# A change to a kernel

A Trainium2 kernel in raw Bass. Each change is traced through the code before it is run; then its result is given, and at the end why.

## The inputs

From the reference program:

~~~python
kernel_name = 'mk_cond_seq_d4_seqx_r8_f13a5c'
~~~

The reference program's inputs, by name, type and shape:

~~~text
x: float32 [2, 512, 144]
cond_1152: float32 [2, 144]
L0_cond_Wq: float32 [144, 144]
L0_cond_Wk: float32 [144, 144]
L0_cond_Wv: float32 [144, 144]
L0_cond_Wp: float32 [144, 144]
L0_cond_bp: float32 [144]
L0_cond_W1: float32 [144, 576]
L0_cond_b1: float32 [576]
L0_cond_W2: float32 [576, 144]
L0_cond_b2: float32 [144]
L0_cond_Wa: float32 [144, 864]
L0_cond_ba: float32 [864]
L1_cond_w_qkv: float32 [144, 432]
L1_cond_b_qkv: float32 [432]
L1_cond_w_proj: float32 [144, 144]
L1_cond_b_proj: float32 [144]
L1_cond_w_fc1: float32 [144, 576]
L1_cond_b_fc1: float32 [576]
L1_cond_w_fc2: float32 [576, 144]
L1_cond_b_fc2: float32 [144]
L1_cond_w_ada: float32 [144, 864]
L1_cond_b_ada: float32 [864]
L2_cond_W_qkv: float32 [144, 432]
L2_cond_b_qkv: float32 [432]
L2_cond_W_proj: float32 [144, 144]
L2_cond_b_proj: float32 [144]
L2_cond_W_fc1: float32 [144, 576]
L2_cond_b_fc1: float32 [576]
L2_cond_W_fc2: float32 [576, 144]
L2_cond_b_fc2: float32 [144]
L2_cond_W_ada: float32 [144, 864]
L2_cond_b_ada: float32 [864]
L3_cond_ln1_w: float32 [144]
L3_cond_ln1_b: float32 [144]
L3_cond_wq: float32 [144, 144]
L3_cond_wk: float32 [144, 144]
L3_cond_wv: float32 [144, 144]
L3_cond_wo: float32 [144, 144]
L3_cond_wo_b: float32 [144]
L3_cond_ln2_w: float32 [144]
L3_cond_ln2_b: float32 [144]
L3_cond_fc1_w: float32 [144, 576]
L3_cond_fc1_b: float32 [576]
L3_cond_fc2_w: float32 [576, 144]
L3_cond_fc2_b: float32 [144]
L3_cond_ada_w: float32 [144, 864]
L3_cond_ada_b: float32 [864]
~~~

## The kernel

This version passes the check below. Parts that the changes do not touch are left out, as marked.

~~~python
from contextlib import ExitStack
import concourse.bass as bass
from concourse import mybir
F32 = mybir.dt.float32
F32R = mybir.dt.float32r
BF16 = mybir.dt.bfloat16
ACT = mybir.ActivationFunctionType
ALU = mybir.AluOpType
AX_X = mybir.AxisListType.X
P = 128
LAYERS = 4
B, T, D = 2, 512, 144
HEADS = 16
HD = D // HEADS
HID = 4 * D
TT = T // P
QUAD = 4
GROUPS = HEADS // QUAD
DREM = D - P
REM = 3 * DREM + 2
SROWS = 3 * HD
MROW = SROWS
PADD = 32
SUM = 2 * HD
HT = -(-HID // P)
HLAST = HID - (HT - 1) * P
LEAD = 5
UNITS = [(l, b, g) for l in range(LAYERS) for b in range(B) for g in range(GROUPS)]
QUARTERS = TT * len(UNITS)
EPS = (1e-6, 1e-6, 1e-6, 1e-5)
MLP_FUNC = (ACT.Silu, ACT.Gelu_apprx_tanh, ACT.Gelu_apprx_tanh, ACT.Gelu)
NEG = -1e30
NC = 8
SCALE = HD ** -0.5
class Step:
    def __init__(self, kind, a, bj, n, l=0, b=0, half=0, side=0, gp=0, gg=0, p=0, u=0, t=0, e=None, m=None):
        self.kind, self.a, self.bj, self.n = kind, a, bj, n
        self.l, self.b, self.half = l, b, half
        self.side, self.gp, self.gg, self.p = side, gp, gg, p
        self.u, self.t, self.e, self.m = u, t, e, m
def make_plan():
    plan = []
    jobs = {"a": 0, "b": 0}
    made = {}
    def add(kind, a=0, bb=0, **k):
        plan.append(Step(kind, jobs["a"], jobs["b"], made.get(kind, 0), **k))
        jobs["a"] += a
        jobs["b"] += bb
        made[kind] = made.get(kind, 0) + 1
    def chain(l, b):
        at = {0: [("copy", dict(b=b, gg=1)), ("norm", dict(b=b, gg=1, p=0)), ("norm", dict(b=b, gg=1, p=1))],
              1: [("norm", dict(b=b, gg=1, p=2)), ("norm", dict(b=b, gg=1, p=3))],
              2: [("proj", dict(a=1, l=l, b=b))],
              4: [("spread", dict(bb=2, l=l, b=b, half=1))],
              5: [("w1", dict(bb=HT, l=l, b=b))],
              6: [("w2", dict(a=1, l=l, b=b))]}
        if l + 1 < LAYERS:
            at.update(entry(l + 1, b))
        return at
    def entry(l, b):
        return {8: [("spread", dict(bb=2, l=l, b=b, half=0))],
                9: [("qk", dict(a=1, l=l, b=b, side=1, gp=0))],
                10: [("qk", dict(a=1, l=l, b=b, side=0, gp=0))],
                11: [("v", dict(bb=2, l=l, b=b)), ("qk", dict(a=1, l=l, b=b, side=1, gp=1))],
                12: [("qk", dict(a=1, l=l, b=b, side=0, gp=1))]}
    add("stats", b=0)
    for steps in entry(0, 0).values():
        for kind, k in steps:
            add(kind, **k)
    dense = {2: [("stats", dict(b=1))]}
    for k, v in entry(0, 1).items():
        dense.setdefault(k - 4, []).extend(v)
    for l in range(LAYERS):
        for b in range(B):
            own = 4 * GROUPS * (B * l + b)
            dense.setdefault(own + 8, []).extend(
                [("copy", dict(b=b, gg=0)), ("norm", dict(b=b, gg=0, p=0))])
            for p in (1, 2, 3):
                dense.setdefault(own + 8 + p, []).append(("norm", dict(b=b, gg=0, p=p)))
            for k, v in chain(l, b).items():
                dense.setdefault(own + 16 + k, []).extend(v)
    for t in range(-LEAD, max(max(dense) + 1, QUARTERS + 1)):
        if t >= -1 and t % TT == TT - 1 and t < QUARTERS - 1:
            add("shift", a=1, u=(t + 1) // TT)
        e = t if 0 <= t < QUARTERS else None
        m = t + LEAD if t + LEAD < QUARTERS else None
        if e is not None or m is not None or t == QUARTERS:
            add("attend", a=0 if m is None else 2, bb=0 if e is None else QUAD, t=t, e=e, m=m)
        for kind, k in dense.get(t, []):
            add(kind, **k)
    return plan
def span(l, tile):
    return P * tile if l == 0 else 0
def program(nc, A, out):
    plan = make_plan()
    ctx = ExitStack()
    with ctx:
        def sb(name, shape, dt=F32):
            return ctx.enter_context(nc.sbuf_tensor(name, shape, dt))
        def sem(name):
            return ctx.enter_context(nc.semaphore(name))
        X = sb("X", [P, B * TT, D])
        w_qk = sb("w_qk", [P, 2, 2, GROUPS, P])
        r_qk = sb("r_qk", [REM, 2, 2, GROUPS, P], F32R)
        raw_qk = sb("raw_qk", [P, 2 * D])
        w_v = sb("w_v", [P, LAYERS, D])
        w_1 = sb("w_1", [P, LAYERS, HID])
        NR = 3 * D + HID
        raw_r = sb("raw_r", [REM, NR])
        r_mu = sb("r_mu", [REM, NR])
        r_vw = sb("r_vw", [REM, LAYERS, D + HID], F32R)
        w_2 = sb("w_2", [P, LAYERS, HT, D])
        w_p = sb("w_p", [P, LAYERS, 2, D])
        cT = sb("cT", [P, B])
# ... lines 115 to 120 left out
        modr = sb("modr", [REM, LAYERS, 4, B])
# ... lines 122 to 124 left out
        consts = sb("consts", [P, NC])
        kones = sb("kones", [REM, PADD - SROWS])
        ident = sb("ident", [P, P])
        identb = sb("identb", [P, P], BF16)
        maskS = sb("maskS", [P, P], BF16)
        maskT = sb("maskT", [P, P], BF16)
        half = sb("half", [P, TT])
        Qs = sb("Qs", [P, B, GROUPS, T], F32R)
        Ks = sb("Ks", [P, B, GROUPS, T], F32R)
        V = sb("V", [P, B, TT, HEADS, PADD])
        probs = sb("probs", [P, 2 * QUAD, T])
        ada = probs[:, :, :].rearrange("p a b -> p (a b)")[:, 0:LAYERS * 6 * D].rearrange(
            "p (l n) -> p l n", l=LAYERS)
# ... lines 138 to 146 left out
        st = sb("st", [P, TT, 6])
        mv = sb("mv", [P, TT, 2])
        ve = sb("ve", [P, TT])
        rstd = sb("rstd", [P, TT])
        XE = 180
        xe = sb("xe", [P, TT, XE])
        hmain = sb("hmain", [P, T])
        yrem = sb("yrem", [REM, T])
        hrnd = sb("hrnd", [REM, T])
        hrem = sb("hrem", [REM, T], F32R)
        hid = sb("hid", [P, HT, T])
        N3 = 4 * 3 * DREM
# ... lines 159 to 161 left out
        ringA = ctx.enter_context(nc.psum_tensor("ringA", [P, 2, 2, T], F32))
        ringB = ctx.enter_context(nc.psum_tensor("ringB", [P, 3, T], F32))
        ctxP = ctx.enter_context(nc.psum_tensor("ctxP", [P, T], F32))
        def gate_out(l, h, b):
            bank, at = divmod((l * 2 + h) * B + b, 3)
            where = (ringA[:, 1, 0, :], ringA[:, 1, 1, :], ringB[:, 0, :], ringB[:, 1, :], ringB[:, 2, :],
                     ctxP[:, :])[bank]
            return where[:, at * D:(at + 1) * D]
        small_in = sem("small_in")
        x_in = sem("x_in")
        w_in = [sem(f"w_in{l}") for l in range(LAYERS)]
        ada_in = sem("ada_in")
        cleared = sem("cleared")
        consts_ok = sem("consts_ok")
        pool_ops = sem("pool_ops")
# ... lines 177 to 182 left out
        w_ok = sem("w_ok")
        a_ready, a_free = sem("a_ready"), sem("a_free")
        b_ready, b_free = sem("b_ready"), sem("b_free")
        rounded = sem("rounded")
        mrow_ok = sem("mrow_ok")
        pv_done = sem("pv_done")
        ctx_free = sem("ctx_free")
        norm_ok = sem("norm_ok")
        stats_ok = sem("stats_ok")
        xhat_ok = sem("xhat_ok")
        hrem_ok = sem("hrem_ok")
        x_done = sem("x_done")
        stored = sem("stored")
        exps_before = {}
        for s in plan:
            if s.kind == "attend" and s.e is not None:
                exps_before[s.e] = s.bj + QUAD
        shift_job = {s.u: s.a for s in plan if s.kind == "shift"}
        qk_job = {(s.l, s.b, s.side, s.gp): s for s in plan if s.kind == "qk"}
        v_job = {(s.l, s.b): s for s in plan if s.kind == "v"}
        ln_job = {(s.l, s.b, s.half): s for s in plan if s.kind == "spread"}
        w1_job = {(s.l, s.b): s for s in plan if s.kind == "w1"}
        qk_steps = [s for s in plan if s.kind == "qk"]
        ln_steps = [s for s in plan if s.kind == "spread"]
        n_w = [0] * LAYERS
        n_small = [0]
        block = ctx.enter_context(nc.Block())
        def load(eng, semaphore, dst, src, counter, i=0):
            eng.dma_start(dst, src).then_inc(semaphore, 16)
            counter[i] += 16
        n_ada = [0]
        def load_layer(eng, l):
            if l > 0:
                eng.wait_ge(w_ok, l)
            load(eng, w_in[l], raw_qk[:, :], A["w_main"][l, :, 0:2 * D], n_w, l)
            load(eng, w_in[l], raw_r[:, :], A["w_rem"][l], n_w, l)
            load(eng, w_in[l], w_v[:, l, :], A["w_main"][l, :, 2 * D:3 * D], n_w, l)
            load(eng, w_in[l], w_1[:, l, :], A["w_main"][l, :, 3 * D:NR], n_w, l)
            load(eng, w_in[l], w_p[:, l, :, :], A["w_p"][l], n_w, l)
            load(eng, w_in[l], w_2[:, l, :, :], A["w_2"][l], n_w, l)
        @block.sync
        def _(sp):
            x_v = A["x"].rearrange("b (t p) d -> p (b t) d", p=P)
            sp.dma_start(X[:, :, :], x_v).then_inc(x_in, 16)
            load_layer(sp, 0)
            load(sp, ada_in, ada, A["ada_main"], n_ada)
            load(sp, ada_in, adar, A["ada_rem"], n_ada)
            load(sp, ada_in, ada3, A["ada3_main"], n_ada)
            load(sp, ada_in, adar3, A["ada3_rem"], n_ada)
            for l in range(1, LAYERS):
                load_layer(sp, l)
            out_v = out.rearrange("b (t p) d -> p (b t) d", p=P)
            for b in range(B):
                sp.wait_ge(x_done, b + 1)
                sp.dma_start(out_v[:, b * TT:(b + 1) * TT, :], X[:, b * TT:(b + 1) * TT, :]).then_inc(stored, 16)
            sp.wait_ge(stored, 16 * B)
        @block.scalar
        def _(act):
# ... lines 241 to 251 left out
            for s in plan:
# ... lines 253 to 265 left out
                elif s.kind == "spread":
                    v0 = 2 * s.half
                    if s.n == 0:
                        act.wait_ge(mod_ok, 1)
                    act.wait_ge(b_ready, s.bj + 1)
                    nc.scalar.activation(hmain[:, :], ringB[:, s.bj % 3, :], ACT.Identity,
                                         scale=mod[:, s.l, v0 + 1, s.b:s.b + 1],
                                         bias=mod[:, s.l, v0, s.b:s.b + 1]).then_inc(b_free, 1)
                    act.wait_ge(b_ready, s.bj + 2)
                    if s.n >= 1:
                        act.wait_ge(hrem_ok, s.n)
                    nc.scalar.activation(yrem[:, :], ringB[0:REM, (s.bj + 1) % 3, :], ACT.Identity,
                                         scale=modr[:, s.l, v0 + 1, s.b:s.b + 1],
                                         bias=modr[:, s.l, v0, s.b:s.b + 1]).then_inc(b_free, 1)
                elif s.kind == "qk":
                    act.wait_ge(a_ready, s.a + 1)
                    if s.n >= 1:
                        act.wait_ge(a_free, qk_steps[s.n - 1].a + 1)
                    nc.scalar.activation(part[:, :, :], ringA[:, s.a % 2, :, :], ACT.Copy).then_inc(rounded, 1)
                elif s.kind == "v":
                    for i in range(2):
                        job = s.bj + i
                        act.wait_ge(b_ready, job + 1)
                        if s.n == 0 and i == 0:
                            act.wait_ge(cleared, 1)
# ... lines 291 to 307 left out
        def _(pool):
            done = [0]
            def then(ins):
                done[0] += 1
                return ins.then_inc(pool_ops, 1)
            def settled():
                pool.wait_ge(pool_ops, done[0])
# ... lines 315 to 336 left out
            settled()
            nc.gpsimd.memset(mrow[:, :, :], 0.0).then_inc(cleared, 1)
            def stack_weights(l):
                pool.wait_ge(w_in[l], n_w[l])
                if l == 0:
                    pool.wait_ge(small_in, n_small[0])
                if l >= 2:
                    pool.wait_ge(a_ready, qk_job[l - 2, B - 1, 0, 1].a + 1)
                settled()
                then(nc.gpsimd.tensor_copy(r_mu[:, :].bitcast(F32R), raw_r[:, :]))
                settled()
                then(nc.gpsimd.tensor_scalar(r_mu[:, :], r_mu[:, :], consts[0:REM, 3:4], None, ALU.mult))
                settled()
                then(nc.gpsimd.tensor_tensor(r_vw[:, l, :], raw_r[:, 2 * D:NR], r_mu[:, 2 * D:NR], ALU.add))
                then(nc.gpsimd.tensor_tensor(raw_r[:, 0:2 * D], raw_r[:, 0:2 * D], r_mu[:, 0:2 * D], ALU.add))
                settled()
                for i in range(2):
                    for dst, raw in ((w_qk, raw_qk), (r_qk, raw_r)):
                        to = dst[:, l % 2, i].rearrange("p g (j c) -> p (g j) c", c=PADD)
                        frm = raw[:, i * D:(i + 1) * D].rearrange("p (h d) -> p h d", d=HD)
                        for r in range(3):
                            then(nc.gpsimd.tensor_copy(to[:, :, r * HD:(r + 1) * HD], frm))
                        pad = to[:, :, SROWS:PADD]
                        if dst is r_qk and i == 1:
                            ones = kones[:, :].rearrange("p (a c) -> p a c", a=1).broadcast_to(
                                [REM, HEADS, PADD - SROWS])
                            then(nc.gpsimd.tensor_copy(pad, ones))
                        elif dst is r_qk:
                            then(nc.gpsimd.memset(pad.bitcast(F32), 0.0))
                        else:
                            then(nc.gpsimd.memset(pad, 0.0))
                settled()
                nc.gpsimd.tensor_copy(half[:, 0:1], half[:, 1:2]).then_inc(w_ok, 1)
            stack_weights(0)
            for s in plan:
                if s.kind == "spread":
                    pool.wait_ge(stats_ok, s.n + 1)
                    settled()
                    then(nc.gpsimd.tensor_scalar(ve[:, :], mv[:, :, 1], EPS[s.l], None, ALU.add))
                    settled()
                    then(nc.gpsimd.tensor_tensor(rstd[:, :], ve[:, :], half[:, :], ALU.pow))
                    settled()
                    if s.n >= 1:
                        pool.wait_ge(b_ready, ln_steps[s.n - 1].bj + 2)
                    for tt in range(TT):
                        x = X[:, s.b * TT + tt, :]
                        then(nc.gpsimd.tensor_scalar(xe[:, tt, 0:P], x[:, 0:P], mv[:, tt, 0:1],
                                                     rstd[:, tt:tt + 1], ALU.subtract, ALU.mult))
                        rep = x[:, P:D].rearrange("p (a c) -> p a c", a=1).broadcast_to([P, 3, DREM])
                        then(nc.gpsimd.tensor_scalar(
                            xe[:, tt, P:P + 3 * DREM].rearrange("p (a c) -> p a c", a=3), rep,
                            mv[:, tt, 0:1], rstd[:, tt:tt + 1], ALU.subtract, ALU.mult))
                    settled()
                    nc.gpsimd.tensor_copy(ve[:, 0:1], ve[:, 1:2]).then_inc(xhat_ok, 1)
                    pool.wait_ge(b_free, s.bj + 2)
                    then(nc.gpsimd.tensor_copy(hrnd[:, :].bitcast(F32R), yrem[:, :]))
                    settled()
                    then(nc.gpsimd.tensor_scalar(hrnd[:, :], hrnd[:, :], consts[0:REM, 2:3], None, ALU.mult))
                    settled()
                    nc.gpsimd.tensor_tensor(hrem[:, :], yrem[:, :], hrnd[:, :], ALU.add).then_inc(hrem_ok, 1)
                    if s.n == 0:
                        stack_weights(1)
                    elif s.b == B - 1 and s.half == 1 and s.l < LAYERS - 2:
                        stack_weights(s.l + 2)
        @block.vector
        def _(dve):
            done = [0]
            def then(ins):
                done[0] += 1
                return ins.then_inc(dve_ops, 1)
            def settled():
                dve.wait_ge(dve_ops, done[0])
            dve.wait_ge(silu_c, 2)
            dve.wait_ge(small_in, n_small[0])
            then(nc.vector.tensor_scalar(sR[:, :], sR[:, :], consts[:, 4:5], consts[:, 5:6], ALU.mult, ALU.add))
            settled()
# ... lines 413 to 415 left out
            settled()
            dve.wait_ge(silu_b, 1)
            dve.wait_ge(mod_mm, LAYERS)
            src = ringA[:, 0, 0, 0:LAYERS * 4 * B].rearrange("p (l v b) -> p l v b", l=LAYERS, v=4)
            srcr = ringA[0:3 * DREM, 0, 1, 0:LAYERS * 4 * B].rearrange("p (l v b) -> p l v b", l=LAYERS, v=4)
# ... lines 421 to 435 left out
            for l in range(LAYERS):
                for h in range(2):
                    for b in range(B):
                        cp = nc.vector.tensor_copy(gate[:, l, h, b, :], gate_out(l, h, b))
                        if (l, h, b) == (LAYERS - 1, 1, B - 1):
                            cp.then_inc(mod_ok, 1)
                        else:
                            then(cp)
            dve.wait_ge(mod_ok, 2)
            settled()
            stats_made = [0]
            def stats(b):
                if stats_made[0]:
                    dve.wait_ge(xhat_ok, stats_made[0])
                stats_made[0] += 1
                for tt in range(TT):
                    then(nc.vector.bn_stats(st[:, tt, :], X[:, b * TT + tt, :]))
                settled()
                for tt in range(TT):
                    cp = nc.vector.bn_aggr(mv[:, tt, :], st[:, tt, :])
                    if tt == TT - 1:
                        cp.then_inc(stats_ok, 1)
                    else:
                        then(cp)
            def residual(s, h, last_use):
                dve.wait_ge(a_ready, s.a + 1)
                prod = ringA[:, s.a % 2, :, 0:2 * D]
                for k in range(2):
                    g = gate[:, s.l, h, s.b, :].rearrange("p (a d) -> p a d", a=1).broadcast_to([P, 2, D])
                    ins = nc.vector.tensor_tensor(tmp[:, 2 * k:2 * k + 2, :],
                                                  prod[:, k, :].rearrange("p (a d) -> p a d", d=D), g, ALU.mult)
                    if k == 1:
                        ins.then_inc(a_free, 1)
                    else:
                        then(ins)
                dve.wait_ge(a_free, s.a + 1)
                settled()
                xs = X[:, s.b * TT:(s.b + 1) * TT, :]
                add = nc.vector.tensor_tensor(xs, xs, tmp[:, :, :], ALU.add)
                if last_use:
                    add.then_inc(x_done, 1)
                else:
                    then(add)
                    settled()
                    stats(s.b)
            copies = 0
            for s in plan:
                if s.kind == "stats":
                    dve.wait_ge(x_in, 16)
                    stats(s.b)
                elif s.kind == "attend" and s.m is not None:
                    l, b, g = UNITS[s.m // TT]
                    qt = s.m % TT
                    n = P * (qt + 1) if l == 0 else T
                    if s.m == 0:
                        dve.wait_ge(cleared, 1)
                    for jj in range(2):
                        dve.wait_ge(a_ready, s.a + jj + 1)
                        if qt == 0 and jj == 0:
                            settled()
                            if s.m >= TT:
                                dve.wait_ge(mrow_ok, s.m // TT)
                        nc.vector.reduce_max(mx[:, qt, 2 * jj:2 * jj + 2], ringA[:, (s.a + jj) % 2, :, 0:n],
                                             AX_X).then_inc(a_free, 1)
                    if qt == TT - 1:
                        dve.wait_ge(a_free, s.a + 2)
                        if s.m // TT >= 1:
                            dve.wait_ge(a_ready, shift_job[s.m // TT - 1] + 1)
                        cols = mrow[:, :, :].rearrange("p t (j c) -> p t j c", c=PADD)
                        then(nc.vector.tensor_scalar(cols[:, :, :, MROW], mx[:, :, :], -1.0, None, ALU.mult))
                        settled()
                        nc.vector.scalar_tensor_tensor(out=cols[:, :, :, MROW + 1], in0=mx[:, :, :], scalar=-1.0,
                                                       in1=cols[:, :, :, MROW], op0=ALU.mult,
                                                       op1=ALU.subtract).then_inc(mrow_ok, 1)
                elif s.kind == "shift":
                    l, b, g = UNITS[s.u]
                    dve.wait_ge(a_ready, s.a + 1)
                    nc.vector.tensor_tensor(Qs[:, b, g, :], ringA[:, s.a % 2, 0, :], Qs[:, b, g, :].bitcast(F32),
                                            ALU.add).then_inc(a_free, 1)
                elif s.kind == "qk":
                    dve.wait_ge(rounded, s.n + 1)
                    dst = (Ks if s.side else Qs)[:, s.b, 2 * s.gp:2 * s.gp + 2, :]
                    nc.vector.scalar_tensor_tensor(out=dst, in0=part[:, :, :].bitcast(F32),
                                                   scalar=consts[:, s.side:s.side + 1],
                                                   in1=ringA[:, s.a % 2, :, :], op0=ALU.mult,
                                                   op1=ALU.add).then_inc(a_free, 1)
                elif s.kind == "copy":
                    dve.wait_ge(pv_done, 8 * (copies + 1))
                    settled()
                    if copies:
# ... lines 526 to 545 left out
        def _(pe):
            def mm(out_, lhsT, rhs, start, stop):
                return nc.tensor.matmul(out_, lhsT, rhs, start=start, stop=stop)
# ... lines 549 to 551 left out
            VARS = (0, 1, 3, 4)
# ... lines 553 to 575 left out
            def claim_a(job):
                if job >= 2:
                    pe.wait_ge(a_free, job - 1)
            def claim_b(job):
                if job >= 3:
                    pe.wait_ge(b_free, job - 2)
            def weights(s):
                pe.wait_ge(w_ok, s.l + 1)
                pe.wait_ge(w_in[s.l], n_w[s.l])
            for s in plan:
                if s.kind == "shift":
                    claim_a(s.a)
                    pe.wait_ge(mrow_ok, s.u + 1)
                    for qt in range(TT):
                        last = mm(ringA[:, s.a % 2, 0, qt * P:(qt + 1) * P], mrow[:, qt, :], identb[:, :], True, True)
                    last.then_inc(a_ready, 1)
                elif s.kind == "attend":
                    def score_t(j):
                        l, b, g = UNITS[s.e // TT]
                        kt = s.e % TT
                        job = s.bj + j
                        rows = slice(PADD * j, PADD * j + MROW + 2)
                        q0 = span(l, kt)
                        base = min(q0, T - 2 * P)
                        claim_b(job)
                        if kt == 0 and j == 0:
                            pe.wait_ge(a_free, shift_job[s.e // TT] + 1)
                        last = mm(ringB[:, job % 3, 0:T - base], Ks[rows, b, g, kt * P:(kt + 1) * P],
                                  Qs[rows, b, g, base:T], True, l > 0)
                        if l == 0:
                            last = mm(ringB[:, job % 3, q0 - base:q0 - base + P], identb[:, :], maskT[:, :],
                                      False, True)
                        last.then_inc(b_ready, 1)
                    def score(jj):
                        l, b, g = UNITS[s.m // TT]
                        qt = s.m % TT
                        job = s.a + jj
                        n = max(P * (qt + 1), 2 * P) if l == 0 else T
                        claim_a(job)
                        if qt == 0 and jj == 0:
                            pe.wait_ge(a_free, max(qk_job[l, b, 0, g // 2].a, qk_job[l, b, 1, g // 2].a) + 1)
                        for i in range(2):
                            j = 2 * jj + i
                            rows = slice(PADD * j, PADD * j + SROWS)
                            last = mm(ringA[:, job % 2, i, 0:n], Qs[rows, b, g, qt * P:(qt + 1) * P],
                                      Ks[rows, b, g, 0:n], True, l > 0)
                            if l == 0:
                                last = mm(ringA[:, job % 2, i, qt * P:(qt + 1) * P], identb[:, :], maskS[:, :],
                                          False, True)
                        last.then_inc(a_ready, 1)
                    def weigh():
                        e = s.t - 1
# ... lines 628 to 670 left out
                elif s.kind == "qk":
# ... lines 672 to 676 left out
                    for i in range(2):
                        g = 2 * s.gp + i
                        mm(ringA[:, s.a % 2, i, :], w_qk[:, s.l % 2, s.side, g, :], hmain[:, :], True, False)
                        last = mm(ringA[:, s.a % 2, i, :], r_qk[:, s.l % 2, s.side, g, :], hrem[:, :], False, True)
                    last.then_inc(a_ready, 1)
                elif s.kind == "v":
                    for i in range(2):
                        claim_b(s.bj + i)
                        for k in range(2):
                            tt = 2 * i + k
                            o = ringB[:, (s.bj + i) % 3, k * D:(k + 1) * D]
                            mm(o, hmain[:, tt * P:(tt + 1) * P], w_v[:, s.l, :], True, False)
                            last = mm(o, hrem[:, tt * P:(tt + 1) * P], r_vw[:, s.l, 0:D], False, True)
                        last.then_inc(b_ready, 1)
                elif s.kind == "w1":
                    ln = ln_job[s.l, s.b, 1]
                    weights(s)
                    pe.wait_ge(b_free, ln.bj + 1)
                    pe.wait_ge(hrem_ok, ln.n + 1)
                    for m in range(HT):
                        rows = P if m < HT - 1 else HLAST
                        claim_b(s.bj + m)
                        o = ringB[0:rows, (s.bj + m) % 3, :]
                        mm(o, w_1[:, s.l, m * P:m * P + rows], hmain[:, :], True, False)
                        last = mm(o, r_vw[:, s.l, D + m * P:D + m * P + rows], hrem[:, :], False, True)
                        last.then_inc(b_ready, 1)
                elif s.kind == "w2":
                    claim_a(s.a)
                    pe.wait_ge(b_free, w1_job[s.l, s.b].bj + HT)
                    for tt in range(TT):
                        o = ringA[:, s.a % 2, tt // 2, (tt % 2) * D:(tt % 2 + 1) * D]
# ... lines 708 to 712 left out
def kernel(**inputs):
# ... lines 714 to 716 left out
    I = {name: np.asarray(a) for name, a in inputs.items()}
# ... lines 718 to 721 left out
    w1 = [I["L0_cond_W1"], I["L1_cond_w_fc1"], I["L2_cond_W_fc1"], I["L3_cond_fc1_w"]]
    b1 = [I["L0_cond_b1"], I["L1_cond_b_fc1"], I["L2_cond_b_fc1"], I["L3_cond_fc1_b"]]
    w2 = [I["L0_cond_W2"], I["L1_cond_w_fc2"], I["L2_cond_W_fc2"], I["L3_cond_fc2_w"]]
# ... lines 725 to 731 left out
    w_main = np.stack([a[0:P] for a in all1])
    w_rem = np.stack([np.concatenate([a[P:D]] * 3 + [v[None]] * 2, 0) for a, v in zip(all1, bias1)])
# ... lines 734 to 754 left out
    consts = np.zeros((P, NC), np.float32)
# ... lines 756 to 770 left out
    for name, a in {"x": I["x"], "c_main": I["cond_1152"].T[0:P], "c_rem": c_rem, "ln_main": ln[0:P],
# ... lines 772 to 777 left out
        args[name] = nc.dram_tensor(f"in_{name}", a.shape, mybir.dt.from_np(a.dtype), kind="ExternalInput").ap()
    out = nc.dram_tensor("out_x", (B, T, D), F32, kind="ExternalOutput").ap()
# ... lines 780 to 782 left out
~~~

## The check

Each version is built for the chip and then run in the instruction-level simulator with its race detector on. The run must end, and the outputs must be finite and agree with the reference within bounds. A version can fail by a data race, a semaphore race, a deadlock, NaN or inf, wrong values, a read of memory that it has not written, or a refusal by the build. The simulator fills memory that was never written with NaN and refuses most reads of bytes that still belong to an earlier tile.

## Change 1, to the kernel above

~~~diff
--- before.py
+++ after.py
@@ -33,11 +33,13 @@
 NC = 8
 SCALE = HD ** -0.5
 class Step:
-    def __init__(self, kind, a, bj, n, l=0, b=0, half=0, side=0, gp=0, gg=0, p=0, u=0, t=0, e=None, m=None):
+    def __init__(self, kind, a, bj, n, l=0, b=0, half=0, side=0, gp=0, gg=0, p=0, u=0, t=0, e=None, m=None,
+                 norm=None):
         self.kind, self.a, self.bj, self.n = kind, a, bj, n
         self.l, self.b, self.half = l, b, half
         self.side, self.gp, self.gg, self.p = side, gp, gg, p
         self.u, self.t, self.e, self.m = u, t, e, m
+        self.norm = norm
 def make_plan():
     plan = []
     jobs = {"a": 0, "b": 0}
@@ -51,18 +53,18 @@
         at = {0: [("copy", dict(b=b, gg=1)), ("norm", dict(b=b, gg=1, p=0)), ("norm", dict(b=b, gg=1, p=1))],
               1: [("norm", dict(b=b, gg=1, p=2)), ("norm", dict(b=b, gg=1, p=3))],
               2: [("proj", dict(a=1, l=l, b=b))],
-              4: [("spread", dict(bb=2, l=l, b=b, half=1))],
-              5: [("w1", dict(bb=HT, l=l, b=b))],
-              6: [("w2", dict(a=1, l=l, b=b))]}
+              3: [("spread", dict(bb=2, l=l, b=b, half=1))],
+              4: [("w1", dict(bb=HT, l=l, b=b))],
+              5: [("w2", dict(a=1, l=l, b=b))]}
         if l + 1 < LAYERS:
             at.update(entry(l + 1, b))
         return at
     def entry(l, b):
-        return {8: [("spread", dict(bb=2, l=l, b=b, half=0))],
-                9: [("qk", dict(a=1, l=l, b=b, side=1, gp=0))],
-                10: [("qk", dict(a=1, l=l, b=b, side=0, gp=0))],
-                11: [("v", dict(bb=2, l=l, b=b)), ("qk", dict(a=1, l=l, b=b, side=1, gp=1))],
-                12: [("qk", dict(a=1, l=l, b=b, side=0, gp=1))]}
+        return {6: [("spread", dict(bb=2, l=l, b=b, half=0))],
+                7: [("qk", dict(a=1, l=l, b=b, side=1, gp=0))],
+                8: [("qk", dict(a=1, l=l, b=b, side=0, gp=0))],
+                10: [("v", dict(bb=2, l=l, b=b)), ("qk", dict(a=1, l=l, b=b, side=1, gp=1))],
+                11: [("qk", dict(a=1, l=l, b=b, side=0, gp=1))]}
     add("stats", b=0)
     for steps in entry(0, 0).values():
         for kind, k in steps:
@@ -84,8 +86,10 @@
             add("shift", a=1, u=(t + 1) // TT)
         e = t if 0 <= t < QUARTERS else None
         m = t + LEAD if t + LEAD < QUARTERS else None
+        spread = [k for kind, k in dense.get(t, []) if kind == "spread"]
         if e is not None or m is not None or t == QUARTERS:
-            add("attend", a=0 if m is None else 2, bb=0 if e is None else QUAD, t=t, e=e, m=m)
+            add("attend", a=0 if m is None else 2, bb=0 if e is None else QUAD, t=t, e=e, m=m,
+                norm=spread[0] if spread and m is not None else None)
         for kind, k in dense.get(t, []):
             add(kind, **k)
     return plan
@@ -104,11 +108,11 @@
         r_qk = sb("r_qk", [REM, 2, 2, GROUPS, P], F32R)
         raw_qk = sb("raw_qk", [P, 2 * D])
         w_v = sb("w_v", [P, LAYERS, D])
-        w_1 = sb("w_1", [P, LAYERS, HID])
+        w_1 = sb("w_1", [P, 2, HID])
         NR = 3 * D + HID
         raw_r = sb("raw_r", [REM, NR])
         r_mu = sb("r_mu", [REM, NR])
-        r_vw = sb("r_vw", [REM, LAYERS, D + HID], F32R)
+        r_vw = sb("r_vw", [REM, 2, D + HID], F32R)
         w_2 = sb("w_2", [P, LAYERS, HT, D])
         w_p = sb("w_p", [P, LAYERS, 2, D])
         cT = sb("cT", [P, B])
@@ -131,6 +135,8 @@
         half = sb("half", [P, TT])
         Qs = sb("Qs", [P, B, GROUPS, T], F32R)
         Ks = sb("Ks", [P, B, GROUPS, T], F32R)
+        Qz = sb("Qz", [P, 2, QUAD, T], F32R)
+        Kz = sb("Kz", [P, 2, QUAD, T], F32R)
         V = sb("V", [P, B, TT, HEADS, PADD])
         probs = sb("probs", [P, 2 * QUAD, T])
         ada = probs[:, :, :].rearrange("p a b -> p (a b)")[:, 0:LAYERS * 6 * D].rearrange(
@@ -152,7 +158,7 @@
         xe = sb("xe", [P, TT, XE])
         hmain = sb("hmain", [P, T])
         yrem = sb("yrem", [REM, T])
-        hrnd = sb("hrnd", [REM, T])
+        hrnd = sb("hrnd", [REM, T], F32R)
         hrem = sb("hrem", [REM, T], F32R)
         hid = sb("hid", [P, HT, T])
         N3 = 4 * 3 * DREM
@@ -170,6 +176,7 @@
         small_in = sem("small_in")
         x_in = sem("x_in")
         w_in = [sem(f"w_in{l}") for l in range(LAYERS)]
+        raw_in = sem("raw_in")
         ada_in = sem("ada_in")
         cleared = sem("cleared")
         consts_ok = sem("consts_ok")
@@ -184,11 +191,15 @@
         a_ready, a_free = sem("a_ready"), sem("a_free")
         b_ready, b_free = sem("b_ready"), sem("b_free")
         rounded = sem("rounded")
+        apart_zero = sem("apart_zero")
+        qz_in = [sem(f"qz_in{i}") for i in range(2)]
+        kz_in = [sem(f"kz_in{i}") for i in range(2)]
         mrow_ok = sem("mrow_ok")
         pv_done = sem("pv_done")
         ctx_free = sem("ctx_free")
         norm_ok = sem("norm_ok")
         stats_ok = sem("stats_ok")
+        rstd_ok = sem("rstd_ok")
         xhat_ok = sem("xhat_ok")
         hrem_ok = sem("hrem_ok")
         x_done = sem("x_done")
@@ -197,6 +208,7 @@
         for s in plan:
             if s.kind == "attend" and s.e is not None:
                 exps_before[s.e] = s.bj + QUAD
+        attend_m = {s.m: s for s in plan if s.kind == "attend" and s.m is not None}
         shift_job = {s.u: s.a for s in plan if s.kind == "shift"}
         qk_job = {(s.l, s.b, s.side, s.gp): s for s in plan if s.kind == "qk"}
         v_job = {(s.l, s.b): s for s in plan if s.kind == "v"}
@@ -205,32 +217,65 @@
         qk_steps = [s for s in plan if s.kind == "qk"]
         ln_steps = [s for s in plan if s.kind == "spread"]
         n_w = [0] * LAYERS
+        n_raw = [0] * LAYERS
         n_small = [0]
         block = ctx.enter_context(nc.Block())
         def load(eng, semaphore, dst, src, counter, i=0):
             eng.dma_start(dst, src).then_inc(semaphore, 16)
             counter[i] += 16
         n_ada = [0]
-        def load_layer(eng, l):
+        def load_raw(eng, l):
             if l > 0:
                 eng.wait_ge(w_ok, l)
-            load(eng, w_in[l], raw_qk[:, :], A["w_main"][l, :, 0:2 * D], n_w, l)
-            load(eng, w_in[l], raw_r[:, :], A["w_rem"][l], n_w, l)
+            load(eng, raw_in, raw_qk[:, :], A["w_main"][l, :, 0:2 * D], n_raw, l)
+            load(eng, raw_in, raw_r[:, :], A["w_rem"][l], n_raw, l)
+        def load_w1(eng, l):
+            if l >= 2:
+                eng.wait_ge(b_ready, w1_job[l - 2, B - 1].bj + HT)
+            load(eng, w_in[l], w_1[:, l % 2, :], A["w_main"][l, :, 3 * D:NR], n_w, l)
+        def load_rest(eng, l):
             load(eng, w_in[l], w_v[:, l, :], A["w_main"][l, :, 2 * D:3 * D], n_w, l)
-            load(eng, w_in[l], w_1[:, l, :], A["w_main"][l, :, 3 * D:NR], n_w, l)
             load(eng, w_in[l], w_p[:, l, :, :], A["w_p"][l], n_w, l)
             load(eng, w_in[l], w_2[:, l, :, :], A["w_2"][l], n_w, l)
         @block.sync
         def _(sp):
             x_v = A["x"].rearrange("b (t p) d -> p (b t) d", p=P)
             sp.dma_start(X[:, :, :], x_v).then_inc(x_in, 16)
-            load_layer(sp, 0)
+            load_raw(sp, 0)
+            load_rest(sp, 0)
+            load_w1(sp, 0)
             load(sp, ada_in, ada, A["ada_main"], n_ada)
             load(sp, ada_in, adar, A["ada_rem"], n_ada)
             load(sp, ada_in, ada3, A["ada3_main"], n_ada)
             load(sp, ada_in, adar3, A["ada3_rem"], n_ada)
+            load_raw(sp, 1)
+            load_w1(sp, 1)
             for l in range(1, LAYERS):
-                load_layer(sp, l)
+                load_rest(sp, l)
+            def apart(what, u):
+                l, b, g = UNITS[u]
+                src, dst, sems, side = (Qs, Qz, qz_in, 0) if what == "q" else (Ks, Kz, kz_in, 1)
+                sp.wait_ge(a_free, qk_job[l, b, side, g // 2].a + 1)
+                if u < 2:
+                    sp.wait_ge(apart_zero, 1)
+                elif what == "q":
+                    sp.wait_ge(a_ready, attend_m[4 * (u - 2) + 3].a + 2)
+                else:
+                    sp.wait_ge(b_ready, exps_before[4 * (u - 2) + 3])
+                for j in range(QUAD):
+                    rows = slice(PADD * j, PADD * (j + 1))
+                    sp.dma_start(dst[rows, u % 2, j, :].bitcast(F32),
+                                 src[rows, b, g, :].bitcast(F32)).then_inc(sems[u % 2], 16)
+            apart("q", 0)
+            for u in range(len(UNITS)):
+                apart("k", u)
+                if u + 1 < len(UNITS):
+                    apart("q", u + 1)
+                for l in range(2, LAYERS):
+                    if u == B * GROUPS * (l - 2) + 2:
+                        load_raw(sp, l)
+                    if u == B * GROUPS * (l - 1) + 2:
+                        load_w1(sp, l)
             out_v = out.rearrange("b (t p) d -> p (b t) d", p=P)
             for b in range(B):
                 sp.wait_ge(x_done, b + 1)
@@ -274,9 +319,11 @@
                     act.wait_ge(b_ready, s.bj + 2)
                     if s.n >= 1:
                         act.wait_ge(hrem_ok, s.n)
-                    nc.scalar.activation(yrem[:, :], ringB[0:REM, (s.bj + 1) % 3, :], ACT.Identity,
-                                         scale=modr[:, s.l, v0 + 1, s.b:s.b + 1],
-                                         bias=modr[:, s.l, v0, s.b:s.b + 1]).then_inc(b_free, 1)
+                    for to in (yrem, hrnd):
+                        last = nc.scalar.activation(to[:, :], ringB[0:REM, (s.bj + 1) % 3, :], ACT.Identity,
+                                                    scale=modr[:, s.l, v0 + 1, s.b:s.b + 1],
+                                                    bias=modr[:, s.l, v0, s.b:s.b + 1])
+                    last.then_inc(b_free, 1)
                 elif s.kind == "qk":
                     act.wait_ge(a_ready, s.a + 1)
                     if s.n >= 1:
@@ -337,17 +384,18 @@
             settled()
             nc.gpsimd.memset(mrow[:, :, :], 0.0).then_inc(cleared, 1)
             def stack_weights(l):
-                pool.wait_ge(w_in[l], n_w[l])
+                pool.wait_ge(raw_in, 32 * (l + 1))
                 if l == 0:
                     pool.wait_ge(small_in, n_small[0])
                 if l >= 2:
                     pool.wait_ge(a_ready, qk_job[l - 2, B - 1, 0, 1].a + 1)
+                    pool.wait_ge(b_ready, w1_job[l - 2, B - 1].bj + HT)
                 settled()
                 then(nc.gpsimd.tensor_copy(r_mu[:, :].bitcast(F32R), raw_r[:, :]))
                 settled()
                 then(nc.gpsimd.tensor_scalar(r_mu[:, :], r_mu[:, :], consts[0:REM, 3:4], None, ALU.mult))
                 settled()
-                then(nc.gpsimd.tensor_tensor(r_vw[:, l, :], raw_r[:, 2 * D:NR], r_mu[:, 2 * D:NR], ALU.add))
+                then(nc.gpsimd.tensor_tensor(r_vw[:, l % 2, :], raw_r[:, 2 * D:NR], r_mu[:, 2 * D:NR], ALU.add))
                 then(nc.gpsimd.tensor_tensor(raw_r[:, 0:2 * D], raw_r[:, 0:2 * D], r_mu[:, 0:2 * D], ALU.add))
                 settled()
                 for i in range(2):
@@ -371,29 +419,9 @@
             for s in plan:
                 if s.kind == "spread":
                     pool.wait_ge(stats_ok, s.n + 1)
-                    settled()
-                    then(nc.gpsimd.tensor_scalar(ve[:, :], mv[:, :, 1], EPS[s.l], None, ALU.add))
-                    settled()
-                    then(nc.gpsimd.tensor_tensor(rstd[:, :], ve[:, :], half[:, :], ALU.pow))
-                    settled()
                     if s.n >= 1:
-                        pool.wait_ge(b_ready, ln_steps[s.n - 1].bj + 2)
-                    for tt in range(TT):
-                        x = X[:, s.b * TT + tt, :]
-                        then(nc.gpsimd.tensor_scalar(xe[:, tt, 0:P], x[:, 0:P], mv[:, tt, 0:1],
-                                                     rstd[:, tt:tt + 1], ALU.subtract, ALU.mult))
-                        rep = x[:, P:D].rearrange("p (a c) -> p a c", a=1).broadcast_to([P, 3, DREM])
-                        then(nc.gpsimd.tensor_scalar(
-                            xe[:, tt, P:P + 3 * DREM].rearrange("p (a c) -> p a c", a=3), rep,
-                            mv[:, tt, 0:1], rstd[:, tt:tt + 1], ALU.subtract, ALU.mult))
-                    settled()
-                    nc.gpsimd.tensor_copy(ve[:, 0:1], ve[:, 1:2]).then_inc(xhat_ok, 1)
-                    pool.wait_ge(b_free, s.bj + 2)
-                    then(nc.gpsimd.tensor_copy(hrnd[:, :].bitcast(F32R), yrem[:, :]))
-                    settled()
-                    then(nc.gpsimd.tensor_scalar(hrnd[:, :], hrnd[:, :], consts[0:REM, 2:3], None, ALU.mult))
-                    settled()
-                    nc.gpsimd.tensor_tensor(hrem[:, :], yrem[:, :], hrnd[:, :], ALU.add).then_inc(hrem_ok, 1)
+                        pool.wait_ge(xhat_ok, s.n)
+                    nc.gpsimd.tensor_tensor(rstd[:, :], ve[:, :], half[:, :], ALU.pow).then_inc(rstd_ok, 1)
                     if s.n == 0:
                         stack_weights(1)
                     elif s.b == B - 1 and s.half == 1 and s.l < LAYERS - 2:
@@ -406,6 +434,8 @@
                 return ins.then_inc(dve_ops, 1)
             def settled():
                 dve.wait_ge(dve_ops, done[0])
+            then(nc.vector.memset(Qz[:, :, :, :].bitcast(F32), 0.0))
+            nc.vector.memset(Kz[:, :, :, :].bitcast(F32), 0.0).then_inc(apart_zero, 1)
             dve.wait_ge(silu_c, 2)
             dve.wait_ge(small_in, n_small[0])
             then(nc.vector.tensor_scalar(sR[:, :], sR[:, :], consts[:, 4:5], consts[:, 5:6], ALU.mult, ALU.add))
@@ -443,20 +473,29 @@
                             then(cp)
             dve.wait_ge(mod_ok, 2)
             settled()
-            stats_made = [0]
-            def stats(b):
-                if stats_made[0]:
-                    dve.wait_ge(xhat_ok, stats_made[0])
-                stats_made[0] += 1
+            def stats(b, l):
                 for tt in range(TT):
                     then(nc.vector.bn_stats(st[:, tt, :], X[:, b * TT + tt, :]))
                 settled()
                 for tt in range(TT):
-                    cp = nc.vector.bn_aggr(mv[:, tt, :], st[:, tt, :])
-                    if tt == TT - 1:
-                        cp.then_inc(stats_ok, 1)
-                    else:
-                        then(cp)
+                    then(nc.vector.bn_aggr(mv[:, tt, :], st[:, tt, :]))
+                settled()
+                nc.vector.tensor_scalar(ve[:, :], mv[:, :, 1], EPS[l], None, ALU.add).then_inc(stats_ok, 1)
+            def normalise(s):
+                dve.wait_ge(rstd_ok, s.n + 1)
+                if s.n >= 1:
+                    dve.wait_ge(b_ready, ln_steps[s.n - 1].bj + 2)
+                for tt in range(TT):
+                    x = X[:, s.b * TT + tt, :]
+                    then(nc.vector.tensor_scalar(xe[:, tt, 0:P], x[:, 0:P], mv[:, tt, 0:1],
+                                                 rstd[:, tt:tt + 1], ALU.subtract, ALU.mult))
+                    rep = x[:, P:D].rearrange("p (a c) -> p a c", a=1).broadcast_to([P, 3, DREM])
+                    last = nc.vector.tensor_scalar(
+                        xe[:, tt, P:P + 3 * DREM].rearrange("p (a c) -> p a c", a=3), rep,
+                        mv[:, tt, 0:1], rstd[:, tt:tt + 1], ALU.subtract, ALU.mult)
+                    if tt < TT - 1:
+                        then(last)
+                last.then_inc(xhat_ok, 1)
             def residual(s, h, last_use):
                 dve.wait_ge(a_ready, s.a + 1)
                 prod = ringA[:, s.a % 2, :, 0:2 * D]
@@ -477,12 +516,14 @@
                 else:
                     then(add)
                     settled()
-                    stats(s.b)
+                    stats(s.b, s.l + h)
+            normed = {ln_job[s.norm["l"], s.norm["b"], s.norm["half"]].n
+                      for s in plan if s.kind == "attend" and s.norm}
             copies = 0
             for s in plan:
                 if s.kind == "stats":
                     dve.wait_ge(x_in, 16)
-                    stats(s.b)
+                    stats(s.b, 0)
                 elif s.kind == "attend" and s.m is not None:
                     l, b, g = UNITS[s.m // TT]
                     qt = s.m % TT
@@ -497,6 +538,8 @@
                                 dve.wait_ge(mrow_ok, s.m // TT)
                         nc.vector.reduce_max(mx[:, qt, 2 * jj:2 * jj + 2], ringA[:, (s.a + jj) % 2, :, 0:n],
                                              AX_X).then_inc(a_free, 1)
+                        if jj == 0 and s.norm:
+                            normalise(ln_job[s.norm["l"], s.norm["b"], s.norm["half"]])
                     if qt == TT - 1:
                         dve.wait_ge(a_free, s.a + 2)
                         if s.m // TT >= 1:
@@ -512,6 +555,13 @@
                     dve.wait_ge(a_ready, s.a + 1)
                     nc.vector.tensor_tensor(Qs[:, b, g, :], ringA[:, s.a % 2, 0, :], Qs[:, b, g, :].bitcast(F32),
                                             ALU.add).then_inc(a_free, 1)
+                elif s.kind == "spread":
+                    if s.n not in normed:
+                        normalise(s)
+                    dve.wait_ge(b_free, s.bj + 2)
+                    nc.vector.scalar_tensor_tensor(out=hrem[:, :], in0=hrnd[:, :].bitcast(F32),
+                                                   scalar=consts[0:REM, 2:3], in1=yrem[:, :],
+                                                   op0=ALU.mult, op1=ALU.add).then_inc(hrem_ok, 1)
                 elif s.kind == "qk":
                     dve.wait_ge(rounded, s.n + 1)
                     dst = (Ks if s.side else Qs)[:, s.b, 2 * s.gp:2 * s.gp + 2, :]
@@ -594,14 +644,15 @@
                         l, b, g = UNITS[s.e // TT]
                         kt = s.e % TT
                         job = s.bj + j
-                        rows = slice(PADD * j, PADD * j + MROW + 2)
+                        unit = s.e // TT
                         q0 = span(l, kt)
                         base = min(q0, T - 2 * P)
                         claim_b(job)
                         if kt == 0 and j == 0:
-                            pe.wait_ge(a_free, shift_job[s.e // TT] + 1)
-                        last = mm(ringB[:, job % 3, 0:T - base], Ks[rows, b, g, kt * P:(kt + 1) * P],
-                                  Qs[rows, b, g, base:T], True, l > 0)
+                            pe.wait_ge(a_free, shift_job[unit] + 1)
+                            pe.wait_ge(kz_in[unit % 2], 16 * QUAD * (unit // 2 + 1))
+                        last = mm(ringB[:, job % 3, 0:T - base], Kz[:, unit % 2, j, kt * P:(kt + 1) * P],
+                                  Qs[:, b, g, base:T], True, l > 0)
                         if l == 0:
                             last = mm(ringB[:, job % 3, q0 - base:q0 - base + P], identb[:, :], maskT[:, :],
                                       False, True)
@@ -609,16 +660,17 @@
                     def score(jj):
                         l, b, g = UNITS[s.m // TT]
                         qt = s.m % TT
+                        unit = s.m // TT
                         job = s.a + jj
                         n = max(P * (qt + 1), 2 * P) if l == 0 else T
                         claim_a(job)
                         if qt == 0 and jj == 0:
                             pe.wait_ge(a_free, max(qk_job[l, b, 0, g // 2].a, qk_job[l, b, 1, g // 2].a) + 1)
+                            pe.wait_ge(qz_in[unit % 2], 16 * QUAD * (unit // 2 + 1))
                         for i in range(2):
                             j = 2 * jj + i
-                            rows = slice(PADD * j, PADD * j + SROWS)
-                            last = mm(ringA[:, job % 2, i, 0:n], Qs[rows, b, g, qt * P:(qt + 1) * P],
-                                      Ks[rows, b, g, 0:n], True, l > 0)
+                            last = mm(ringA[:, job % 2, i, 0:n], Qz[:, unit % 2, j, qt * P:(qt + 1) * P],
+                                      Ks[:, b, g, 0:n], True, l > 0)
                             if l == 0:
                                 last = mm(ringA[:, job % 2, i, qt * P:(qt + 1) * P], identb[:, :], maskS[:, :],
                                           False, True)
@@ -686,7 +738,7 @@
                             tt = 2 * i + k
                             o = ringB[:, (s.bj + i) % 3, k * D:(k + 1) * D]
                             mm(o, hmain[:, tt * P:(tt + 1) * P], w_v[:, s.l, :], True, False)
-                            last = mm(o, hrem[:, tt * P:(tt + 1) * P], r_vw[:, s.l, 0:D], False, True)
+                            last = mm(o, hrem[:, tt * P:(tt + 1) * P], r_vw[:, s.l % 2, 0:D], False, True)
                         last.then_inc(b_ready, 1)
                 elif s.kind == "w1":
                     ln = ln_job[s.l, s.b, 1]
@@ -697,8 +749,8 @@
                         rows = P if m < HT - 1 else HLAST
                         claim_b(s.bj + m)
                         o = ringB[0:rows, (s.bj + m) % 3, :]
-                        mm(o, w_1[:, s.l, m * P:m * P + rows], hmain[:, :], True, False)
-                        last = mm(o, r_vw[:, s.l, D + m * P:D + m * P + rows], hrem[:, :], False, True)
+                        mm(o, w_1[:, s.l % 2, m * P:m * P + rows], hmain[:, :], True, False)
+                        last = mm(o, r_vw[:, s.l % 2, D + m * P:D + m * P + rows], hrem[:, :], False, True)
                         last.then_inc(b_ready, 1)
                 elif s.kind == "w2":
                     claim_a(s.a)
~~~

### Trace

1. Hunks in diff order.
- `Step` gains `norm`.
- `chain` moves spread/w1/w2 from 4/5/6 to 3/4/5. `entry` moves from 8,9,10,11,12 to 6,7,8,10,11.
- The attend step carries `norm` when `dense[t]` holds a spread.
- `w_1` and `r_vw` shrink to two slots. `Qz` and `Kz` are added. `hrnd` becomes F32R.
- New semaphores: `raw_in`, `apart_zero`, `qz_in`, `kz_in`, `rstd_ok`.
- Loads are split into `load_raw`, `load_w1`, `load_rest`. `apart` copies 32-row strips on sync.
- ScalarE writes both `yrem` and `hrnd`.
- Pool's spread keeps only the pow. DVE takes over `ve`, `xe` and `hrem`, through `stats`, `normalise` and a new spread branch.
- PE scores use full 128-row operands from `Qz`/`Kz`. Indices become `l % 2`.

2. Space. `Qz` and `Kz` add 2*4*512*4 = 16384 bytes each. `w_1` gives back 4608 and `r_vw` 5760. The printed buffers come to roughly 197 KB against about 212992 usable bytes. Several declarations are left out, so the total cannot be formed.

3. Do the full-row products keep the old values? For j=1, `Qz[:, slot, 1]` is zero outside rows 32..63, so the other heads of `Ks` drop out. Rows 59..63 of the Q strip come from zero weight pads before the shift. In `score_t`, K rows 29..31 meet Q rows that are zero, since mrow is written only in columns `MROW` and `MROW + 1`. The sums agree.

4. Is `Qz` filled before the first read and before the shift? `apart("q", 0)` waits on `a_free` for the Q job and on `apart_zero`. PE waits `qz_in[0] >= 64`, that is four DMAs of 16. Unit 2 raises it to 128, matching `16 * QUAD * (unit // 2 + 1)`, and is issued only after `attend_m[3].a + 2` on `a_ready`, past unit 0's wait. The shift needs `mrow_ok`, which needs the scores, which needed the copy. This is ordered.

5. `Kz` slot reuse: unit 2 waits for `exps_before[3]` on `b_ready`, the last `score_t` job of unit 0. PE matmuls complete in order, so every reader is done.

6. Weight slots. For l=2, `load_w1` is issued at u = 8*1+2 = 10 and waits for `w1_job[0, 1].bj + HT`. That job sits at t = 16+16+4 = 36. The first layer-2 use is at 32+16+7 = 55. At the same u, `load_raw(3)` waits `w_ok >= 3`, set by `stack_weights(2)`, which also needs the t=36 job. Nothing up to t=36 needs the K copy of unit 11 (first read at e=44). No cycle. For l=3, u=18 waits for t=68 and its first use is at t=87, also fine.

7. Pool neighbours. `stack_weights(0)` ends with `nc.gpsimd.tensor_copy(half[:, 0:1], half[:, 1:2]).then_inc(w_ok, 1)`. Then comes `pool.wait_ge(stats_ok, s.n + 1)` and the pow reading `half`. The removed `settled()` after the `ve` operation used to stand between them. Now no printed wait follows completion of that copy. Per partition, the same Q7 core handles both; the Trainium skill's GPSIMD page warns about partitions written by a different core. Whether the detector reports this same-core pair stays open; it is a possible race.

8. Where does the new `normalise` fall relative to the stats it needs? The plan starts with `dense = {2: [("stats", dict(b=1))]}`. Then `for k, v in entry(0, 1).items(): dense.setdefault(k - 4, []).extend(v)`. The first key is now 6, so the spread goes to t = 2. It was 8-4 = 4 before. So dense[2] = [stats b=1, spread l=0 b=1 half=0].

9. At t = 2 the loop computes `spread = [k for kind, k in dense.get(t, []) if kind == "spread"]`, which is non-empty, and m = 7, not None. The attend step is added with norm = that spread. It is added before `for kind, k in dense.get(t, [])`, hence before the stats step.

10. Numbers. Spread n=0 is entry(0,0) in the prologue; the spread at t=2 is n=1. DVE order: stats(0) takes `stats_ok` to 1; prologue spread n=0 and qk steps; attends for t=-5..1; attend t=2. The only other producer of `stats_ok` is `stats` inside `residual`, first reached by proj at own+18 = 18. So `stats_ok` is 1 on entering attend t=2.

11. In that attend, after the jj=0 `reduce_max`, DVE runs `if jj == 0 and s.norm: normalise(...)`, whose first line is `dve.wait_ge(rstd_ok, s.n + 1)`, i.e. 2. Pool's second pow sits behind `pool.wait_ge(stats_ok, s.n + 1)`, also 2. The second `stats_ok` increment is in `stats(s.b, 0)` for b=1, later in the DVE stream than the blocked wait. DVE waits on Pool and Pool on DVE.

12. Could anything else release it? `rstd_ok` is incremented only by that pow. `stats_ok` is incremented only by DVE's `stats`. No other engine touches either in printed lines, and the DVE sequencer does not pass a wait. The cycle does not depend on timing.

13. Do other layers show the same cycle? For own=0, proj at 18 runs stats inside its residual and the spread is at 19. w2 is at 21 and the spread at 22. Their stats precede the attend that normalises. Only t=2 is wrong.

14. Remaining: `hrem` on DVE waits `b_free >= s.bj + 2`, after both `yrem` and `hrnd` are written. ScalarE rewrites `yrem` and `hrnd` only after `hrem_ok >= s.n`. `stats(s.b, s.l + h)` gives EPS[l] for h=0 and EPS[l+1] for h=1, and h=1 in the last layer is presumably the final use, whose call is left out. These close.

15. Ranking. The missing wait on `half` is only possible as a reported race. The wait at t=2 holds on every schedule: DVE stops inside that attend, `xhat_ok` stops, then PE, ScalarE and sync stop. The forecast is a deadlock.

Verdict before the run: it deadlocks (chance of passing: 3 in 100).

### Result

The version failed with a data race.

~~~text
RaceCondition: Single-core race (core 0)
READ(half) without proper synchronization with prior op WRITE(half) which is Pool instruction #44, but this READ is only synchronized with Pool instructions through #43.
Prior Instruction I-2491 :  PL TensorCopy wait:S[pool_ops]>=36 out=[dt.float32@half_set:[[4, 128], [1, 1]]] in=[dt.float32@half_set+1:[[4, 128], [1, 1]]]  update:S[w_ok]++1
Current Instruction I-2493 :  PL TensorTensor wait:S[stats_ok]>=1 out=[dt.float32@rstd_set:[[4, 128], [1, 4]]] in=[dt.float32@ve_set:[[4, 128], [1, 4]], dt.float32@half_set:[[4, 128], [1, 4]]] op=AluOpType.pow  update:S[rstd_ok]++1
~~~

## Trying a fix

Step 7 found it: Pool #44 is `stack_weights(0)`'s copy into `half`; the pow's `stats_ok` wait covers Pool only through #43. Pool must await its own `w_ok` increment. Steps 8 to 12 give a separate deadlock; `stats` for b=1 must precede t=2.

~~~diff
--- before.py
+++ after.py
@@ -70,5 +70,5 @@
         for kind, k in steps:
             add(kind, **k)
-    dense = {2: [("stats", dict(b=1))]}
+    dense = {1: [("stats", dict(b=1))]}
     for k, v in entry(0, 1).items():
         dense.setdefault(k - 4, []).extend(v)
@@ -416,4 +416,5 @@
                 settled()
                 nc.gpsimd.tensor_copy(half[:, 0:1], half[:, 1:2]).then_inc(w_ok, 1)
+                pool.wait_ge(w_ok, l + 1)
             stack_weights(0)
             for s in plan:
~~~

`w_ok` reaches l + 1 exactly when that call's copy completes, so every later pow is ordered after it. At t = 1 the second `stats_ok` increment precedes the attend that needs it; the prologue's `normalise` has already waited for the first pow, so `ve` and `mv` are free. The earlier stop hid the rest of the run: the strip copies, weight slots and left-out waits remain the risk. A pass is likely. Chance of passing: 77 in 100.

The patched version passed the check.

The pass confirms that both edits together satisfy the check; neither was run alone, so no run shows that the `dense` edit was needed, and the patched version was not run on a chip. It cures the race. Later Pool work gives up any overlap with the `half` copy. The try ties "only through #43" to the `stats_ok` wait; the `pool_ops` wait before the copy supplies that cover. The wait for the first pow frees only `ve`, not `mv` as the try has it: that `normalise` reads `mv` after the wait, and the `settled()` in `stats` stands between those reads and the new `bn_aggr` writes.

## Why change 1 failed

Pool program order alone does not order a write and a later read: this is the message's rule. Before the change, waiting for the `ve` operation, a later Pool operation, covered the copy too. On a chip harm is unlikely: both operands start at partition 0, and the Trainium skill's GPSIMD page has each core finish its share first. A stale column should also hold the same exponent (likely; the fill is not printed).

The trace in hindsight. Step 7 found the exact pair and the lost `settled()`, then left it open: "Whether the detector reports this same-core pair stays open". It assumed that sharing a core might excuse the pair. The printed Pool code places `settled()` between dependent Pool operations over the same partitions, which pointed to a required wait.

Step 15 then ranked it "only possible as a reported race" behind the deadlock. The order was wrong as well: the flagged pow is the one for spread n=0 in the prologue, before the attend at t = 2.

Steps 8 to 12 hold by the code, but the deadlock was not shown by a run, since the race stopped the version first. The patched version lacks this cycle, because `dense = {1: [("stats", dict(b=1))]}` puts that stats step before the attend at t = 2.

Step 2's "roughly 197 KB" for the printed buffers is false: the printed declarations after the change add up to about 180 KB per partition (180,268 bytes). The full total cannot be formed, since declarations are left out.

To carry over. When work moves off Pool, list the `settled()` calls that leave with it. Check whether a Pool write signalled on another semaphore, here `w_ok`, still has a completion wait (on it, on a later Pool operation, or on another engine's signal sent after such a wait) or an explicit drain before the next Pool read or write of the same bytes, even a self-copy used only as a signal.
